# Reordering the kernel's opening: transposes, encoder groups, edge fields and low-half steps, with bank-release numbering to match

A Trainium2 kernel in raw Bass, reviewed for correctness before it was run.

## The reference

~~~python
import numpy as np
import jax
import jax.numpy as jnp
def _softmax(x, axis=-1):
    return jax.nn.softmax(x, axis=axis)
def _gelu(x):
    return jax.nn.gelu(x, approximate=True)
def _silu(x):
    return jax.nn.silu(x)
def _sigmoid(x):
    return jax.nn.sigmoid(x)
def _layernorm(x, axis=-1, eps=1e-05):
    m = jnp.mean(x, axis=axis, keepdims=True)
    v = jnp.var(x, axis=axis, keepdims=True)
    return (x - m) / jnp.sqrt(v + eps)
def _scatter_add(tgt, idx, src, axis=0):
    return tgt.at[idx].add(src)
def _segment_sum(src, seg, n):
    return jax.ops.segment_sum(src, seg, n)
kernel_name = 'mk_gnn_preln_d2_gnn_r8_d3d61d'
def setup_inputs(seed: int=0):
    np.random.seed(seed)
    _w = jnp.asarray
    def _rec_inputs():
        import jax
        import jax.numpy as jnp
        _gk = jax.random.key(seed)
        x = 0.5 + 0.2886 * jax.random.normal(jax.random.fold_in(_gk, 1), (1250, 1024), jnp.float32)
        src = jax.random.randint(jax.random.fold_in(_gk, 2), (20000,), 0, 1250, jnp.int32)
        dst = jax.random.randint(jax.random.fold_in(_gk, 3), (20000,), 0, 1250, jnp.int32)
        _o = jnp.argsort(dst, stable=True)
        src = src[_o]
        dst = dst[_o]
        edge_weight = jax.random.uniform(jax.random.fold_in(_gk, 12), (20000,), jnp.float32, 0.0, 0.999998)
        return (x, src, dst, edge_weight)
    x, src, dst, edge_weight = _rec_inputs()
    def _L0_gnn_setup():
        import jax, jax.numpy as jnp
        import numpy as np
        N_NODES = 6250
        N_EDGES = 100000
        IN_SIZE = 1024
        EMB = 500
        key = jax.random.key(seed)
        ks = jax.random.split(key, 9)
        x = jax.random.uniform(ks[0], (N_NODES, IN_SIZE), dtype=jnp.float32)
        edge_index = jax.random.randint(ks[1], (2, N_EDGES), 0, N_NODES, dtype=jnp.int32)
        edge_weight = jax.random.uniform(ks[2], (N_EDGES,), dtype=jnp.float32)
        s = 0.05
        wenc = jax.random.normal(ks[3], (EMB, IN_SIZE), dtype=jnp.float32) * s
        benc = jax.random.normal(ks[4], (EMB,), dtype=jnp.float32) * s
        wdec = jax.random.normal(ks[5], (IN_SIZE, EMB), dtype=jnp.float32) * s
        bdec = jax.random.normal(ks[6], (IN_SIZE,), dtype=jnp.float32) * s
        conv_weight = jax.random.normal(ks[7], (EMB, EMB), dtype=jnp.float32) * 0.1
        lin_weight = jax.random.normal(ks[8], (EMB, EMB), dtype=jnp.float32) * 0.1 + jnp.eye(EMB, dtype=jnp.float32)
        return {'x': x, 'edge_index': edge_index, 'edge_weight': edge_weight, 'wenc': wenc, 'benc': benc, 'wdec': wdec, 'bdec': bdec, 'conv_weight': conv_weight, 'lin_weight': lin_weight}
    _L0_gnn_all = _L0_gnn_setup()
    _L0_gnn_in = {k: v for k, v in _L0_gnn_all.items() if k in ('wenc', 'benc', 'wdec', 'bdec', 'conv_weight', 'lin_weight')}
    del _L0_gnn_all
    def _L1_gnn_setup():
        import jax, jax.numpy as jnp
        import numpy as np
        N = 2500
        E = 40000
        D_IN = 1024
        D_OUT = 1024
        key = jax.random.key(seed)
        k1, k2, k3, k4 = jax.random.split(key, 4)
        x = jax.random.normal(k1, (N, D_IN), dtype=jnp.float32)
        edge_index = jax.random.randint(k2, (2, E), 0, N, dtype=jnp.int64)
        W = jax.random.normal(k3, (D_OUT, D_IN), dtype=jnp.float32) * (1.0 / np.sqrt(D_IN))
        b = jax.random.normal(k4, (D_OUT,), dtype=jnp.float32) * 0.01
        return {'x': x, 'edge_index': edge_index, 'W': W, 'b': b}
    _L1_gnn_all = _L1_gnn_setup()
    _L1_gnn_in = {k: v for k, v in _L1_gnn_all.items() if k in ('W', 'b')}
    del _L1_gnn_all
    return {'x': x, 'src': src, 'dst': dst, 'edge_weight': edge_weight, 'L0_gnn_wenc': _L0_gnn_in['wenc'], 'L0_gnn_benc': _L0_gnn_in['benc'], 'L0_gnn_wdec': _L0_gnn_in['wdec'], 'L0_gnn_bdec': _L0_gnn_in['bdec'], 'L0_gnn_conv_weight': _L0_gnn_in['conv_weight'], 'L0_gnn_lin_weight': _L0_gnn_in['lin_weight'], 'L1_gnn_W': _L1_gnn_in['W'], 'L1_gnn_b': _L1_gnn_in['b']}
def reference(x, src, dst, edge_weight, L0_gnn_wenc, L0_gnn_benc, L0_gnn_wdec, L0_gnn_bdec, L0_gnn_conv_weight, L0_gnn_lin_weight, L1_gnn_W, L1_gnn_b):
    import jax
    import jax.numpy as jnp
    def _L0_gnn_ref(x, edge_index, edge_weight, wenc, benc, wdec, bdec, conv_weight, lin_weight):
        import jax, jax.numpy as jnp
        import numpy as np
        N_NODES = 6250
        N_EDGES = 100000
        IN_SIZE = 1024
        EMB = 500
        h = jax.nn.sigmoid(x @ wenc.T + benc)
        h2 = h @ conv_weight
        src, dst = (edge_index[0], edge_index[1])
        msgs = h2[src] * edge_weight[:, None]
        agg = jax.ops.segment_sum(msgs, dst, num_segments=x.shape[0])
        hout = agg + h @ lin_weight.T
        p = hout @ wdec.T + bdec
        return p
    def _L1_gnn_ref(x, edge_index, W, b):
        import jax, jax.numpy as jnp
        import numpy as np
        N = 2500
        E = 40000
        D_IN = 1024
        D_OUT = 1024
        num_nodes = x.shape[0]
        self_idx = jnp.arange(num_nodes, dtype=edge_index.dtype)
        ei = jnp.concatenate([edge_index, jnp.stack([self_idx, self_idx], axis=0)], axis=1)
        row, col = (ei[0], ei[1])
        h = jnp.einsum('nd,od->no', x, W) + b
        deg = jnp.zeros((num_nodes,), dtype=h.dtype).at[row].add(1.0)
        deg_inv_sqrt = deg ** (-0.5)
        norm = deg_inv_sqrt[row] * deg_inv_sqrt[col]
        msg = norm[:, None] * h[col]
        out = jax.ops.segment_sum(msg, row, num_segments=num_nodes)
        return out
    edge_index = jnp.stack([src, dst])
    h = jnp.maximum(_layernorm(x, axis=-1), 0.0)
    x = x + _L0_gnn_ref(h, edge_index, edge_weight, L0_gnn_wenc, L0_gnn_benc, L0_gnn_wdec, L0_gnn_bdec, L0_gnn_conv_weight, L0_gnn_lin_weight)
    h = jnp.maximum(_layernorm(x, axis=-1), 0.0)
    x = x + _L1_gnn_ref(h, edge_index, L1_gnn_W, L1_gnn_b)
    return x
_drawn_inputs = setup_inputs
def setup_inputs(seed=0):
    import zlib
    import numpy as np
    out = dict(_drawn_inputs(seed))
    spreads = {}
    factors = {'L0_gnn_benc': 2.943, 'L0_gnn_bdec': 8.0, 'L1_gnn_b': 64.0}
    for name, (base, spread) in spreads.items():
        noise = np.random.default_rng([zlib.crc32(name.encode()), seed]).standard_normal(out[name].shape)
        drawn = base * np.exp(spread * noise) if base else spread * noise
        out[name] = jnp.asarray(drawn.astype(out[name].dtype))
    for name, factor in factors.items():
        out[name] = (out[name] * factor).astype(out[name].dtype)
    return out
~~~

## The kernel before

This version passed the check below.

Parts that the change does not touch are left out, as marked.

~~~python
from contextlib import ExitStack
import concourse.bass as bass
from concourse import mybir
ALU = mybir.AluOpType
ACT = mybir.ActivationFunctionType
AX = mybir.AxisListType.X
F32 = mybir.dt.float32
F32R = mybir.dt.float32r
F16 = mybir.dt.float16
BF16 = mybir.dt.bfloat16
I32 = mybir.dt.int32
U32 = mybir.dt.uint32
NODES, D, F, EDGES = 1250, 1024, 500, 20000
P = 128
T = 10
KD = D // P
KF = 4
FP = KF * P
B = 2 * P
NB = 5
S = 500
NS = 3
W = 25
NW = NODES // W
WS = S // W
WC = W * T
SUB = 5
SD = W // SUB
KC = SD * T
ROWS = NODES // SD
EP = 125
RG = ROWS // EP
ALIGN = 16
ROW = 128
HC = EDGES // ALIGN // EP
CH = EDGES // EP
RING = 3
UNITS = 4
STG = 4
XBANKS = 6
LATE = 2
XRING = 6
WPARTS = 3
LAG = 2
SIGS = 4
FIRST = 6
AHEAD = 2
OPEN = 4.0
PAIR = 2
HSCALE = 1024.0
MAGIC = 12582912.0
EPS = 1e-5
KEY, SLO, W1, W2, W3 = range(5)
NODESP = P * T
HK = KD // 2
LEFTS = 4
ZCOLS = 2 * P * NB
PRODUCTS = (
# ... lines 59 to 66 left out
NP = len(PRODUCTS)
FINAL = {out: p for p, (_, _, out) in enumerate(PRODUCTS)}
CHAIN = {p: max([q for q in range(p) if PRODUCTS[q][1] == PRODUCTS[p][1]], default=None) for p in range(NP)}
LEFT_SUMS = {2: ((0, 0), (1, 0), (0, 0)), 4: ((0, 1), (0, 1), (0, 0)), 5: ((0, 0), (1, 1), (0, 0))}
RIGHTS = (
    (3, (0, 1), (0, 0)),
    (2, (1, 1), "before"),
    (6, (1, 0), "before"),
    (5, (1, 1), (0, 1)),
    (4, (1, 1), None),
    (0, (1, 0), None),
    (1, (0, 0), None),
)
NK = len(RIGHTS) - 2
RIGHT_AT = ((1, 2), (1, 13), (13, 14), (24, 24), (None, 25), (None, 34), (None, 36))
TRADES = ((0, 2), (1, None), (2, 3), (None, 4), (3, None), (4, 5), (None, 6))
def tile_rows(t):
    return min(P, NODES - P * t)
def feat_rows(f):
    return min(P, F - P * f)
def block_cols(b):
    return min(B, NODES - B * b)
def agg_cols(n):
    return min(S, NODES - S * n)
def schedule():
    def turn(b):
        return [("t", b, q) for q in range(KD // 2)]
    def statistics(b):
        return [("stats", 2 * b), ("stats", 2 * b + 1), ("var", 2 * b, 2 * b + 2), ("scale", 2 * b, 2 * b + 2)]
    def norms(b):
        return [("norm", 2 * b), ("norm", 2 * b + 1)]
    def encoder(b):
        return [("e", b, f) for f in range(KF)]
    def mix(*lists):
        return [s for _, _, s in sorted(((j + 0.5) / len(l), i, s) for i, l in enumerate(lists) for j, s in enumerate(l))]
    cut_we = [("cut", "we", k) for k in range(KD)]
    cut_wc = [("cut", "wc", k) for k in range(KF)]
    cut_wl = [("cut", "wl", k) for k in range(KF)]
    opening = [("swl", 0, f) for f in range(KF)]
    t0 = turn(0)
    lo = [("lo", *s) for s in t0]
    first, second, third = statistics(0), statistics(1), statistics(2)
    steps = first + second[:1] + [("starts",)] + norms(0)[:1] + second[1:2] + cut_we[:1] + norms(0)[1:] + cut_we[1:3]
    steps += t0[:1] + second[2:3] + t0[1:2] + lo[:2] + t0[2:3] + lo[2:3] + cut_we[3:6] + t0[3:] + lo[3:] + cut_we[6:]
    steps += [("parts",)] + second[3:] + norms(1)
    e, t1 = encoder(0), turn(1)
    dense = e[:2] + third[:1] + [("fields",)] + e[2:3] + t1[:1] + third[1:2] + t1[1:2] + third[2:3] + t1[2:] + third[3:] + e[3:]
    dense += norms(2) + [("idents",), ("edges",)]
    for b in range(1, NB):
        e = encoder(b)
        dense += e[:1] + (turn(b + 1) if b + 1 < NB else [])
        if b == NB - 2:
            dense += [("load", "wc")]
        if b + 2 < NB:
            dense += mix(e[1:], statistics(b + 2) + norms(b + 2))
        elif b + 1 < NB:
            dense += e[1:]
        else:
            dense += e[1:2] + mix(e[2:], cut_wc)
    dense += [("load", "wl")] + [("g", t) for t in range(4)] + mix(cut_wl, [("g", t) for t in range(4, T)]) + opening[:2]
    def due(w):
        return w + OPEN * (NW - w) / NW
    stream = [(0, ("hot", 0)), (0, ("hot", 1))]
    for w in range(NW):
        stream += [(due(w), ("win", w))]
        if w == WS + STG:
            stream += [(due(w), ("raw", 0))]
        if w + 2 < NW:
            stream += [(due(w), ("hot", w + 2))]
    begin = dense.index(("edges",)) + 1
    total, spent, late = sum(s[0] in ("e", "g", "swl") for s in dense[begin:]), 0, []
    for i, s in enumerate(dense + [("end",)]):
        while stream and i >= begin and (stream[0][0] * total <= spent * NW or s[0] == "end"):
            if stream[0][1] == ("hot", 0):
                steps += [("lo", *g) for g in late]
                late = []
            steps += [stream.pop(0)[1]]
            if len(late) > LAG:
                steps += [("lo", *late.pop(0))]
        if s[0] != "end":
            steps += [s]
            if i >= begin:
                spent += s[0] in ("e", "g", "swl")
        if s[0] in ("e", "g", "t", "edges"):
            late += [s]
        if len(late) > LAG:
            steps += [("lo", *late.pop(0))]
    steps += [("lo", *g) for g in late]
    steps += [("general",)]
    sums = list(range(T))
    for n in range(NS):
        if n:
            steps += [("swl", n, f) for f in range(KF)]
        units = [("unit", n, k) for k in range(T)]
        steps += units[:AHEAD] + (opening[2:] if n == 0 else [])
        for k in range(T):
            steps += units[k + AHEAD:k + AHEAD + 1]
            steps += [("sk", n, k)]
            if n == 0:
                steps += [("degree", k)] + ([("flip", k)] if k < T - 2 else [])
            if (n, k) == (1, 0):
                steps += [("degrees",), ("row",), ("flip", T - 2), ("flip", T - 1)]
            if n == 1 and k > 2:
                steps += [("rowsum", sums.pop(0)) for _ in range(1 if k in (4, 6) else 2) if sums]
            if n == NS - 1 and k % 2 and k > 1:
                steps += [("cut", "wd", k // 2 - 1)]
        if n + 1 < NS:
            steps += [("raw", n + 1)] + ([("load", "wd")] if n == 1 else [])
        steps += [("s", n)]
    for t in range(T):
# ... lines 177 to 181 left out
    shares = [("share", t) for t in range(T)]
    products = [(p, b) for p in range(NP) for b in range(NB)]
    for b in range(NB):
        for f in range(KD):
            steps += [("z", b, f)]
# ... lines 187 to 190 left out
            for i, (_, _, minus) in enumerate(RIGHTS):
                if minus and RIGHT_AT[i][0] == here:
                    steps += [("mix", i, k) for k in range(HK)]
            for i in range(len(RIGHTS)):
                if RIGHT_AT[i][1] == here:
                    steps += [("right", i, k) for k in range(HK)]
        steps += [("fold", b)]
        if b >= NB - LEFTS + 1:
            steps += [("left", *products[b - NB + LEFTS - 1])]
    steps += [("trade",)]
    for i, (p, b) in enumerate(products):
        steps += [("sum", *s) for s in products[i + LEFTS:i + LEFTS + 1] if s[0] in LEFT_SUMS]
        steps += [("left", *s) for s in products[i + LEFTS - 1:i + LEFTS]]
        steps += [("o", p, b)]
        if b == NB - 1 and p + 2 < NP:
            steps += [("fetch", p + 2)]
    return steps
def build(nc, x, edge_rows, heads_dst, nat_src, nat_dst, nat_w,
          wenc, benc, wdec, wconv, wlin, w1, b1, out):
    adj = nc.dram_tensor("adj_scratch", (P, NW, WC), F32).ap()
    rest = nc.dram_tensor("rest_scratch", (P, T, NODES), F16).ap()
    row = nc.dram_tensor("row_scratch", (T, P), F32).ap()
    kept = nc.dram_tensor("right_scratch", (NK, P, 2, HK, D // 2), F32).ap()
    STEPS = schedule()
    banks_of, before_in_bank, accs, frees, his, last, turns = {}, {}, {}, {}, {}, {}, {}
    def bank_for(g, first, n):
        i = turns.get((first, n), 0)
        turns[first, n] = i + 1
        banks_of[g] = first + i % n
        before_in_bank[g] = last.get(banks_of[g])
        last[banks_of[g]] = g
    dense = (0, XBANKS)
    for s in STEPS:
        if s[0] == "p":
            dense = (0, 8)
        if s[0] == "swl":
            bank_for(("s", s[1], s[2]), *dense)
        elif s[0] in ("t", "e", "g", "z", "edges"):
            bank_for(s, *dense)
        elif s[0] == "o":
            if CHAIN[s[1]] is None:
                bank_for(s, *dense)
            else:
                banks_of[s] = banks_of["o", CHAIN[s[1]], s[2]]
                last[banks_of[s]] = s
        elif s[0] == "p":
            for i in range(2):
                bank_for((*s, i), *dense)
        if s[0] in ("t", "e", "g", "z", "s", "p", "o", "edges"):
            parts = {"s": KF, "p": 2}.get(s[0])
            for g in [s] if parts is None else [(*s, i) for i in range(parts)]:
                accs[g] = len(accs)
                if s[0] != "z":
                    frees[g] = len(frees)
                if s[0] in ("t", "g", "s"):
                    his[g] = len(his)
    nth = {(p, b): p * NB + b for p in range(NP) for b in range(NB)}
    sums = {s: i + 1 for i, s in enumerate([s for s in STEPS if s[0] in ("fold", "sum")])}
    mixes = {s[1:]: i + 1 for i, s in enumerate([s for s in STEPS if s[0] == "mix"])}
    made = {p: i for i, (p, _, _) in enumerate(RIGHTS)}
    cuts = {s: i for i, s in enumerate([s for s in STEPS if s[0] == "cut"])}
    with ExitStack() as ctx:
        base = (nc.sbuf_base + 31) // 32 * 32
        def at(name, shape, dt, off):
            n = 1
            for s in shape[1:]:
                n *= s
            assert base + off + n * (2 if dt in (F16, BF16) else 4) <= nc.sbuf_usable_end, name
            return nc.alloc_sbuf_tensor_at(name, shape, dt, offset=base + off)
        def sem(name):
            return ctx.enter_context(nc.semaphore(name))
        top = [0]
        def small(name, shape, dt):
            n = 1
            for s in shape[1:]:
                n *= s
            off = top[0]
            top[0] += (n * (2 if dt in (F16, BF16) else 4) + 31) // 32 * 32
            return at(name, shape, dt, off)
        kkey = small("kkey", [128, ROWS, 2], BF16)
        skey = small("skey", [128, ROWS, 2], BF16)
        wq = small("wq", [128, ROWS, WPARTS, 2], BF16)
        iota_s = small("iota_s", [128, 128], BF16)
        a2_rest = at("a2_rest", [P, T, B], F16, 0)
        dis_row = at("dis_row", [P, NODESP], F32, 0)
        assert top[0] >= T * B * 2
        iota_k = small("iota_k", [128, WC], BF16)
        ident = small("ident", [128, 128], F32)
        ident16 = small("ident16", [128, 128], F16)
        identb = small("identb", [128, 128], BF16)
# ... lines 281 to 306 left out
        R_HT = (top[0] + 31) // 32 * 32
        R_C = R_HT + 40000
        R_H0T = R_HT + 4 * KD * ZCOLS + 4 * 8192 + 1024
        R_STG = R_H0T + 32768
        R_RAW = R_STG + 4000 + SIGS * B * 4
        R_G = R_RAW + 20000
        R_OX = R_G + 40960
        R_X = R_OX + (RING * SUB * (256 + 8 * KC) + 31) // 32 * 32
        R_END = R_X + 4 * 4096
# ... lines 316 to 323 left out
        we = [at(f"we{i}", [P, KD, F], F32R, R_G + 16000 * i) for i in range(2)]
        h0 = [at(f"h0_{i}", [P, D], F32, R_X + 4096 * i if i < 4 else R_G + 32768 + 4096 * (i - 4)) for i in range(XRING)]
        edges = at("edges", [EP, RG, 3, ROW], I32, R_RAW)
        er = [at(f"er{i}", [EP, RG, ROW], F32, R_RAW + 3072 + 1024 * i) for i in range(5)]
        fld = at("fld", [EP, 5, RG, ROW], BF16, R_RAW + 3072 + 1024 * 5)
        heads_i = at("heads_i", [EP, HC], I32, R_RAW + 10752)
        heads = at("heads", [EP, HC], F32, R_RAW + 10880)
        firsts = at("firsts", [EP, ROWS], F16, R_RAW + 11008)
# ... lines 332 to 357 left out
        right = [[both[i][:, j, :, :] for j in range(2)] for i in range(2)]
        second, whole = [[at(f"{n}{i}", [P, HK, D // 2], F32, right_at + 16384 * i + 8192 * j) for i in range(2)]
                        for j, n in enumerate(("second", "whole"))]
        left_at = R_H0T + 20480
        left = [at(f"left{j}", [P, LEFTS, HK, P], F32R, left_at + 2048 * LEFTS * j) for j in range(2)]
# ... lines 363 to 369 left out
        bank = [ctx.enter_context(nc.psum_tensor(f"bank{i}", [128, 512], F32)) for i in range(8)]
        wbank = bank[XBANKS:]
        heads_in = sem("heads_in")
        heads_ready = sem("heads_ready")
        before_ready = sem("before_ready")
# ... lines 375 to 379 left out
        we_in = [sem(f"we_in{i}") for i in range(2)]
        w1_in = [sem(f"w1_in{i}") for i in range(len(RIGHTS))]
        kept_out = [sem(f"kept_out{i}") for i in range(NK)]
        kept_in = {p: sem(f"kept_in{p}") for p in range(2, NP)}
# ... lines 384 to 396 left out
        iotas = sem("iotas")
        idents = sem("idents")
        vec = sem("vec")
        blank = sem("blank")
# ... lines 401 to 459 left out
            eng.wait_ge(acc_ready, accs[g] + 1)
        def hi_done(eng, g):
            eng.wait_ge(hi_ready, his[g] + 1)
        def read_done(eng, g):
            if g[0] == "z":
                eng.wait_ge(zs_ready, KD * g[1] + g[2] + 1)
            else:
                eng.wait_ge(bank_free, frees[g] + 1)
        def cut_done(eng, name, k):
            eng.wait_ge(cut_ready[name], k + 1)
        def cut_lo(eng, ops, s):
            raw_w, parts = cut_of[s[1]]
            eng.wait_ge(cut_hi, cuts[s] + 1)
            ops.tensor_tensor(parts[1][:, s[2], :], raw_w[:, s[2], :], parts[0][:, s[2], :].bitcast(F32),
                              ALU.subtract).then_inc(cut_ready[s[1]], 1)
        def loaded(eng, name, k):
            eng.wait_ge(we_in[k * 2 // KD] if name == "we" else cut_in[name], 16)
        def side(b, place):
            t, h = place
            return zs[:, HK * h:HK * (h + 1), P * (2 * b + t):P * (2 * b + t + 1)]
        def slot_of(i):
            return (i + 1) % 2
        def left_free(eng, p, b):
            i = nth[p, b] - LEFTS
            if i >= 0:
                acc_done(eng, ("o", i // NB, i % NB))
        @block.sync
        def _(sp):
            def rows(a, t):
                return a[P * t:P * t + tile_rows(t), :]
            def load_raw(n, done):
                sp.dma_start(raw[:, 0:agg_cols(n) // W, :, :].rearrange("p w s d -> p w (s d)"),
                             adj[:, WS * n:WS * n + agg_cols(n) // W, :]).then_inc(done, 16)
            sp.dma_start(heads_i[:], heads_dst).then_inc(heads_in, 16)
            for t in range(XRING):
                sp.dma_start(h0[t][0:tile_rows(t), :], rows(x, t)).then_inc(x_in[t], 16)
                if t == 3:
                    for i in range(2):
                        ks = slice(KD // 2 * i, KD // 2 * (i + 1))
                        sp.dma_start(cut_of["we"][0][:, ks, :], wenc.rearrange("(k p) f -> p k f", p=P)[:, ks, :]).then_inc(we_in[i], 16)
            sp.dma_start(benc_c[:], benc).then_inc(benc_in, 16)
            for s in STEPS:
                if s[0] == "win":
                    w = s[1]
                    sp.wait_ge(stage_ready, w + 1)
                    sp.dma_start(adj[:, w, :], stage[:, w % STG, :]).then_inc(stage_out[w % STG], 16)
                elif s[0] == "general":
                    for i in range(STG):
                        sp.wait_ge(stage_out[i], 16 * len(range(i, NW, STG)))
                    sp.wait_ge(missed_ready, 1)
                    m = sp.value_load(missed[0:1, 0:1], min_val=0, max_val=1)
                    with sp.If(m != 0):
                        for i, a in enumerate((nat_src, nat_dst)):
                            sp.dma_start(gen_i[i][:], a).then_inc(gen_in, 16)
                        sp.dma_start(gen[0][:], nat_w).then_inc(gen_in, 16)
                        sp.wait_ge(gen_out, 16 * 2 * NW)
                        sp.wait_ge(gen_deg, NW + 1)
                        sp.wait_ge(raw_in[0], 16)
                        load_raw(0, raw_again)
                    sp.wait_ge(stage_ready, NW)
                elif s[0] == "t" and s[2] == KD // 2 - 1:
                    acc_done(sp, s)
                    for t in range(2 * s[1] + XRING, min(2 * s[1] + XRING + 2, T)):
                        sp.dma_start(h0[t % XRING][0:tile_rows(t), :], rows(x, t)).then_inc(x_in[t], 16)
                elif s == ("load", "wc"):
                    acc_done(sp, ("t", NB - 1, KD // 2 - 1))
                    sp.dma_start(cut_of["wc"][0][:], wconv.rearrange("(k p) f -> p k f", p=P)).then_inc(cut_in["wc"], 16)
                elif s == ("load", "wl"):
                    acc_done(sp, ("e", NB - 1, KF - 1))
                    sp.dma_start(cut_of["wl"][0][:], wlin.rearrange("(k p) f -> p k f", p=P)).then_inc(cut_in["wl"], 16)
                elif s[:2] == ("load", "w1"):
                    def fourth(h):
                        return w1[512 * h[0]:512 * (h[0] + 1), 512 * h[1]:512 * (h[1] + 1)].rearrange("(k p) f -> p k f", p=P)
                    def bring(i):
                        _, first, minus = RIGHTS[i]
                        sp.dma_start(whole[slot_of(i)][:], fourth(first)).then_inc(w1_in[i], 16)
                        if minus and minus != "before":
                            sp.dma_start(second[slot_of(i)][:], fourth(minus)).then_inc(w1_in[i], 16)
                    acc_done(sp, ("p", T - 1, 1))
                    for i in range(2):
# ... lines 540 to 548 left out
                elif s[0] == "fetch":
                    p = s[1]
                    acc_done(sp, ("o", p - 2, NB - 1))
                    sp.dma_start(both[p % 2][:].bitcast(F32), kept[made[p]]).then_inc(kept_in[p], 16)
                elif s[0] == "raw":
                    n = s[1]
                    if n:
                        sp.wait_ge(unit_ready, T * n)
                    else:
                        for i in range(STG):
                            sp.wait_ge(stage_out[i], 16 * len(range(i, WS, STG)))
                    load_raw(n, raw_in[n])
                elif s[0] == "row":
# ... lines 562 to 588 left out
                elif s[0] == "layer1":
# ... lines 590 to 592 left out
                    with sp.If(m != 0):
                        for b in range(NB):
                            if b:
                                sp.wait_ge(rest_used, b)
# ... lines 597 to 608 left out
        def _(pool):
            def iota(o, pattern, first, step):
                nc.gpsimd.iota(o, pattern, base=first, channel_multiplier=step,
                               allow_small_or_imprecise_dtypes=True).then_inc(iotas, 1)
            iota(lane[:], [[1, 128]], 0, 0)
# ... lines 614 to 624 left out
            for s in STEPS:
                if s[0] == "starts":
                    pool.wait_ge(starts_ready, 1)
                    for j in range(RG):
                        nc.gpsimd.indirect_dma_start(edges[:, j, :, :].rearrange("p f e -> p (f e)"), None, edge_rows,
                                                     bass.IndirectOffsetOnAxis(ap=start[:, j:j + 1], axis=0)).then_inc(rows_in, 16)
                    nc.gpsimd.memset(hT[0][96:128, KF - 1, :].bitcast(F32), 1.0).then_inc(bias_rows, 1)
# ... lines 632 to 634 left out
                elif s[0] == "var":
                    t0, t1 = s[1:]
                    pool.wait_ge(var_ready, t0 // 2 + 1)
                    nc.gpsimd.tensor_tensor(std[:, t0:t1], dis[:, t0:t1], minus_half[:, 0:t1 - t0], ALU.pow).then_inc(power_ready, 1)
                elif s[0] == "general":
                    pool.wait_ge(missed_ready, 1)
                    m = pool.value_load(missed[0:1, 0:1], min_val=0, max_val=1)
                    with pool.If(m != 0):
                        pool.wait_ge(stage_ready, NW)
                        nc.gpsimd.memset(dacc[:], 0.0).then_inc(gen_deg, 1)
                        with pool.Fori(0, NW) as w:
                            pool.wait_ge(gen_deg, w + 1)
                            pool.wait_ge(gen_stage, 3 * w + 3)
                            nc.gpsimd.tensor_tensor(dacc[:], dacc[:], stage[:, 1, :], ALU.add).then_inc(gen_deg, 1)
                        pool.wait_ge(gen_deg, NW + 1)
                    pool.wait_ge(stage_ready, NW)
                elif s == ("load", "w1"):
                    acc_done(pool, ("p", T - 1, 1))
                    nc.gpsimd.memset(zs[:, :, NODES:ZCOLS], 0.0).then_inc(pad_ready, 1)
                elif s[0] == "z" and s[2] == 0:
                    b = s[1]
                    m = pool.value_load(missed[0:1, 0:1], min_val=0, max_val=1)
                    with pool.If(m != 0):
                        acc_done(pool, ("z", b - 1, KD - 1) if b else ("p", T - 1, 1))
                        pool.wait_ge(rest_sums, 1)
                        nc.gpsimd.dma_start(a2_rest[:, :, 0:block_cols(b)], rest[:, :, B * b:B * b + block_cols(b)]).then_inc(rest_again, 16)
                        pool.wait_ge(rest_again, 16 * (b + 1))
                    pool.wait_ge(stage_ready, NW)
                elif s[0] == "share":
                    t = s[1]
                    n = tile_rows(t)
                    pool.wait_ge(bt_ready, t + 1)
                    pool.wait_ge(h1_ready, T)
                    nc.gpsimd.tensor_tensor(x1[t][0:n, :], x1[t][0:n, :], bt[0:n, :], ALU.add).then_inc(xo_ready, 1)
        @block.scalar
        def _(act):
            act.wait_ge(iotas, 11)
            nc.scalar.activation(csum[:, 0:1], epsc[:], ACT.Sigmoid)
            act.wait_ge(heads_in, 16)
            nc.scalar.activation(heads[:], heads_i[:], ACT.Copy, bias=-0.5, scale=-1.0).then_inc(heads_ready, 1)
            act.wait_ge(heads_ready, 1)
            for c in range(HC):
                ins = nc.scalar.activation(before[:, c, :], firsts[:], ACT.Sign, bias=heads[:, c:c + 1])
            ins.then_inc(before_ready, 1)
            for s in STEPS:
                if s[0] == "norm":
                    t = s[1]
                    n = tile_rows(t)
                    act.wait_ge(rstd_ready, t // 2 + 1)
                    nc.scalar.activation(h0[t % XRING][0:n, :], h0[t % XRING][0:n, :], ACT.Relu, bias=nbias[0:n, t:t + 1],
                                         scale=rstd[0:n, t:t + 1]).then_inc(relu_ready, 1)
                elif s[0] == "roots1":
                    t = s[1]
                    n = tile_rows(t)
                    act.wait_ge(mv_ready, T + t + 1)
                    nc.scalar.activation(std[0:n, t:t + 1], mv[0:n, t:t + 1, 1], ACT.Sqrt, bias=epsc[0:n, :]).then_inc(std_ready, 1)
                elif s[0] == "degrees":
                    act.wait_ge(deg_sums, 1)
                    nc.scalar.activation(dsq[:], deg[:], ACT.Sqrt).then_inc(dsq_ready, 1)
                elif s[0] == "cut":
                    raw_w, parts = cut_of[s[1]]
                    loaded(act, s[1], s[2])
                    nc.scalar.copy(parts[0][:, s[2], :], raw_w[:, s[2], :]).then_inc(cut_hi, 1)
                elif s[0] == "t":
                    b, q = s[1:]
                    n = block_cols(b)
                    if b >= 2:
                        acc_done(act, ("e", b - 2, KF - 1))
                    acc_done(act, s)
                    nc.scalar.copy(h0T[b % 2][0][:, 2 * q:2 * q + 2, 0:n],
# ... lines 705 to 718 left out
                elif s[0] == "g":
# ... lines 720 to 722 left out
                    nc.scalar.copy(g_[0][0:n, t, :], bank[banks_of[s]][0:n, 0:F]).then_inc(hi_ready, 1)
                elif s[0] == "parts":
                    act.wait_ge(rows_in, 16 * RG)
                    sf, df, a = [e[:] for e in er[0:3]]
                    nc.scalar.copy(fld[:, W1, :, :], edges[:, :, 2, :].bitcast(F32))
                    nc.scalar.activation(a, edges[:, :, 0, :], ACT.Copy, bias=-(P - 1) / (2.0 * P), scale=1.0 / P)
                    nc.scalar.copy(df, edges[:, :, 1, :])
                    nc.scalar.copy(sf, edges[:, :, 0, :]).then_inc(parts_ready, 1)
                elif s[0] == "edges":
                    act.wait_ge(cap_acc, 1)
                    for o, i, c in ((kkey[:], 0, 0), (skey[:], 0, ROWS), (wq[:, :, 0, :], 1, 0), (wq[:, :, 1, :], 1, ROWS)):
# ... lines 734 to 743 left out
                elif s[0] == "general":
                    act.wait_ge(missed_ready, 1)
                    m = act.value_load(missed[0:1, 0:1], min_val=0, max_val=1)
                    with act.If(m != 0):
                        for i in range(STG):
                            act.wait_ge(stage_out[i], 16 * len(range(i, NW, STG)))
                        act.wait_ge(stage_ready, NW)
                        with act.Fori(0, NW) as w:
# ... lines 752 to 767 left out
                elif s[0] == "unit":
# ... lines 769 to 773 left out
                    if u == 0:
                        acc_done(act, ("e", NB - 1, KF - 1))
                    c = agg_cols(n)
                    nc.scalar.copy(units[0][:, u % UNITS, 0:c].rearrange("p (w d) -> p w d", d=W),
# ... lines 778 to 800 left out
                elif s[0] == "left":
# ... lines 802 to 805 left out
                    elif p in LEFT_SUMS:
                        act.wait_ge(summed, sums["sum", p, b])
                    else:
                        act.wait_ge(zs_ready, KD * (b + 1))
                    if b == NB - 1:
                        act.wait_ge(pad_ready, 1)
                    nc.scalar.copy(left[0][:, nth[p, b] % LEFTS, :, :], side(b, PRODUCTS[p][0])).then_inc(left_hi, 1)
                elif s[0] == "right":
                    i, k = s[1:]
                    if (i, k) in mixes:
                        act.wait_ge(mixed, mixes[i, k])
                    else:
                        act.wait_ge(w1_in[i], 16)
                    nc.scalar.copy(right[slot_of(i)][0][:, k, :], whole[slot_of(i)][:, k, :]).then_inc(right_hi, 1)
# ... lines 820 to 828 left out
        def _(dve):
# ... lines 830 to 835 left out
            def divide(o, tmp, a, n):
                link(v.tensor_scalar(tmp, a, 1.0 / n, -(n - 1) / (2.0 * n), ALU.mult, ALU.add))
                link(v.tensor_scalar(o, tmp, MAGIC, MAGIC, ALU.add, ALU.subtract))
            def statistics(t, src, n, rows):
                for i in range(2):
                    if n > 1 and i == 0:
# ... lines 842 to 853 left out
            dve.wait_ge(iotas, 2)
            v.tensor_scalar(ident[:], lane[:], pcol[:], None, ALU.is_equal).then_inc(idents, 1)
            dve.wait_ge(iotas, 4)
            for s in STEPS:
                if s[0] == "stats":
                    t = s[1]
                    n = tile_rows(t)
                    dve.wait_ge(x_in[t], 16)
                    statistics(t, h0[t % XRING][0:n, :], t, n)
                elif s[0] == "starts":
                    dve.wait_ge(starts_acc, 1)
                    link(v.tensor_scalar(start_f[:], wbank[1][0:EP, 2 * ROWS + 2:2 * ROWS + 2 + RG], EP * HC / 2.0 - 1.0, 0.0, ALU.add, ALU.max))
                    v.tensor_copy(start[:], start_f[:]).then_inc(starts_ready, 1)
                elif s[0] == "idents":
                    dve.wait_ge(iotas, 11)
                    v.tensor_scalar(ident16[:], lane[:], pcol[:], None, ALU.is_equal)
                    v.tensor_scalar(identb[:], lane[:], pcol[:], None, ALU.is_equal).then_inc(idents, 1)
                elif s[0] == "var":
                    t0, t1 = s[1:]
                    dve.wait_ge(iotas, 11)
                    dve.wait_ge(mv_ready, t1)
                    v.tensor_scalar(dis[:, t0:t1], mv[:, t0:t1, 1], EPS, None, ALU.add).then_inc(var_ready, 1)
                elif s[0] == "scale":
                    t0, t1 = s[1:]
                    y, q, var = std[:, t0:t1], dsq[:, t0:t1], dis[:, t0:t1]
                    dve.wait_ge(power_ready, t0 // 2 + 1)
                    link(v.scalar_tensor_tensor(q, y, -0.5, y, ALU.mult, ALU.mult))
                    link(v.tensor_tensor(q, q, var, ALU.mult))
                    link(v.scalar_tensor_tensor(rstd[:, t0:t1], q, 1.5, y, ALU.add, ALU.mult))
                    v.scalar_tensor_tensor(nbias[:, t0:t1], mv[:, t0:t1, 0], -1.0, rstd[:, t0:t1], ALU.mult, ALU.mult).then_inc(rstd_ready, 1)
                elif s[0] == "cut":
                    cut_lo(dve, v, s)
                elif s[0] == "fields":
                    dve.wait_ge(parts_ready, 1)
                    wt = edges[:, :, 2, :].bitcast(F32)
                    sf, df, a, b, r = [e[:] for e in er]
                    f = [fld[:, i, :, :] for i in range(5)]
# ... lines 891 to 900 left out
                    v.scalar_tensor_tensor(f[KEY], a, 1.0, sf, ALU.add, ALU.mult).then_inc(fields_ready, 1)
                elif s == ("lo", "edges"):
                    s = s[1:]
                    acc_done(dve, s)
# ... lines 905 to 907 left out
                elif s[0] == "hot":
# ... lines 909 to 922 left out
                    v.tensor_tensor(o_key[:, r, :, 1:, :].rearrange("p w n (c i) -> p w n c i", i=2), key.unsqueeze(2).broadcast_to(shape),
                                    wq[:, ws, :, :].unsqueeze(3).broadcast_to(shape), ALU.mult).then_inc(pair_ready, 1)
                elif s[:2] == ("lo", "t"):
                    s = s[1:]
                    b, q = s[1:]
# ... lines 928 to 1148 left out
        def _(pe):
            def take(g):
# ... lines 1151 to 1154 left out
                return bank[banks_of[g]]
            def product(o, lhs, rhs, first, last):
                pe.matmul(o, lhs[0], rhs[0], start=first, stop=False, skip_group_check=True)
                pe.matmul(o, lhs[0], rhs[1], start=False, stop=False, skip_group_check=True)
                return pe.matmul(o, lhs[1], rhs[0], start=False, stop=last, skip_group_check=True)
            def layer1_z(o, b, f, tiles, parts):
                c = block_cols(b)
                for k in tiles:
# ... lines 1163 to 1174 left out
                return ins
            def layer1(parts):
                for s in STEPS[STEPS.index(("layer1",)) + 1:]:
                    if s[0] == "bias":
                        if len(parts) > 1:
# ... lines 1180 to 1182 left out
                            for b in range(NB):
                                pe.wait_ge(rest_in, 16 * (b + 1))
                                for k in range(T):
                                    n = tile_rows(k)
                                    for t in range(2 * b, 2 * b + 2):
                                        ins = pe.matmul(o[0:tile_rows(t), 2 * t:2 * t + 2],
                                                        a2_rest[0:n, k, P * (t - 2 * b):P * (t - 2 * b) + tile_rows(t)],
                                                        dis16[0:n, k, :], start=(b == 0 and k == 0 and t == 0), stop=(k == T - 1),
                                                        skip_group_check=True)
                                ins.then_inc(rest_used if b < NB - 1 else rest_sums, 1)
                            pe.wait_ge(cb_ready, 1)
                    elif s[0] == "z":
# ... lines 1195 to 1230 left out
            for s in STEPS:
                if s[0] == "edges":
                    pe.wait_ge(fields_ready, 1)
                    pe.wait_ge(idents, 2)
                    for i, (o, c) in enumerate(((wbank[0], 0), (wbank[0], ROWS), (wbank[1], 0), (wbank[1], ROWS), (take(s), 0))):
                        for j in range(RG):
# ... lines 1237 to 1298 left out
                elif s[0] == "general":
                    pe.wait_ge(missed_ready, 1)
                    m = pe.value_load(missed[0:1, 0:1], min_val=0, max_val=1)
                    with pe.If(m != 0):
                        def pair(k, first):
                            pe.wait_ge(gen_pair, k + 1)
                            key, o = gen_key[:], wbank[0]
# ... lines 1306 to 1308 left out
                            ins.then_inc(gen_used, 1)
                        def counted(k, first):
                            pe.wait_ge(gen_pair, k + NW * CH + 1)
                            pe.matmul(wbank[0][:, 0:WC], gen_src[0][:], gen_key[:], start=first, stop=False,
# ... lines 1313 to 1371 left out
def kernel(**inputs):
# ... lines 1373 to 1395 left out
    args = [nc.dram_tensor(n, v.shape, mybir.dt.from_np(v.dtype), kind="ExternalInput").ap() for n, v in arrays.items()]
    out = nc.dram_tensor("out", (NODES, D), F32, kind="ExternalOutput").ap()
# ... lines 1398 to 1401 left out
~~~

## The change

The opening of the schedule is rearranged so that no engine idles while the first node blocks are normalised, transposed and encoded. Identity tiles are built first, block 1 is transposed between the encoder groups of block 0, and the edge-field work moves later. The low-half steps are placed by hand, so a bank's release number now follows the order of the `lo` steps rather than the order of the groups. The small `heads_dst` load moves to ScalarE's own DMA queue, so that it no longer sits in front of the `x` loads.

~~~diff
--- before.py
+++ after.py
@@ -96,34 +96,35 @@
     def norms(b):
         return [("norm", 2 * b), ("norm", 2 * b + 1)]
     def encoder(b):
         return [("e", b, f) for f in range(KF)]
+    def lo(*groups):
+        return [("lo", *g) for g in groups]
     def mix(*lists):
         return [s for _, _, s in sorted(((j + 0.5) / len(l), i, s) for i, l in enumerate(lists) for j, s in enumerate(l))]
     cut_we = [("cut", "we", k) for k in range(KD)]
     cut_wc = [("cut", "wc", k) for k in range(KF)]
     cut_wl = [("cut", "wl", k) for k in range(KF)]
     opening = [("swl", 0, f) for f in range(KF)]
-    t0 = turn(0)
-    lo = [("lo", *s) for s in t0]
+    t0, t1, e = turn(0), turn(1), encoder(0)
     first, second, third = statistics(0), statistics(1), statistics(2)
-    steps = first + second[:1] + [("starts",)] + norms(0)[:1] + second[1:2] + cut_we[:1] + norms(0)[1:] + cut_we[1:3]
-    steps += t0[:1] + second[2:3] + t0[1:2] + lo[:2] + t0[2:3] + lo[2:3] + cut_we[3:6] + t0[3:] + lo[3:] + cut_we[6:]
-    steps += [("parts",)] + second[3:] + norms(1)
-    e, t1 = encoder(0), turn(1)
-    dense = e[:2] + third[:1] + [("fields",)] + e[2:3] + t1[:1] + third[1:2] + t1[1:2] + third[2:3] + t1[2:] + third[3:] + e[3:]
-    dense += norms(2) + [("idents",), ("edges",)]
+    steps = [("idents",)] + first + [("starts",), second[0], norms(0)[0], second[1], norms(0)[1]] + cut_we[:3]
+    steps += t0[:2] + lo(t0[0]) + [second[2], t0[2]] + lo(t0[1]) + [t0[3]] + lo(t0[2]) + cut_we[3:6] + [second[3], cut_we[6]]
+    steps += lo(t0[3]) + [cut_we[7]] + norms(1)
+    steps += [third[0], e[0], e[1], t1[0], ("parts",), third[1], t1[1], third[2]] + t1[2:] + lo(e[0]) + norms(2)[:1] + lo(t1[0])
+    steps += [third[3]] + lo(e[1]) + [e[2], ("fields",)] + lo(e[2], t1[1], t1[2]) + [e[3]] + lo(t1[3]) + norms(2)[1:]
+    dense = [("edges",)]
     for b in range(1, NB):
-        e = encoder(b)
-        dense += e[:1] + (turn(b + 1) if b + 1 < NB else [])
+        eb = encoder(b)
+        dense += eb[:1] + (turn(b + 1) if b + 1 < NB else [])
         if b == NB - 2:
             dense += [("load", "wc")]
         if b + 2 < NB:
-            dense += mix(e[1:], statistics(b + 2) + norms(b + 2))
+            dense += mix(eb[1:], statistics(b + 2) + norms(b + 2))
         elif b + 1 < NB:
-            dense += e[1:]
+            dense += eb[1:]
         else:
-            dense += e[1:2] + mix(e[2:], cut_wc)
+            dense += eb[1:2] + mix(eb[2:], cut_wc)
     dense += [("load", "wl")] + [("g", t) for t in range(4)] + mix(cut_wl, [("g", t) for t in range(4, T)]) + opening[:2]
     def due(w):
         return w + OPEN * (NW - w) / NW
     stream = [(0, ("hot", 0)), (0, ("hot", 1))]
@@ -133,9 +134,9 @@
             stream += [(due(w), ("raw", 0))]
         if w + 2 < NW:
             stream += [(due(w), ("hot", w + 2))]
     begin = dense.index(("edges",)) + 1
-    total, spent, late = sum(s[0] in ("e", "g", "swl") for s in dense[begin:]), 0, []
+    total, spent, late = sum(s[0] in ("e", "g", "swl") for s in dense[begin:]), 0, [e[3]]
     for i, s in enumerate(dense + [("end",)]):
         while stream and i >= begin and (stream[0][0] * total <= spent * NW or s[0] == "end"):
             if stream[0][1] == ("hot", 0):
                 steps += [("lo", *g) for g in late]
@@ -239,12 +240,14 @@
         if s[0] in ("t", "e", "g", "z", "s", "p", "o", "edges"):
             parts = {"s": KF, "p": 2}.get(s[0])
             for g in [s] if parts is None else [(*s, i) for i in range(parts)]:
                 accs[g] = len(accs)
-                if s[0] != "z":
+                if s[0] in ("s", "p", "o"):
                     frees[g] = len(frees)
                 if s[0] in ("t", "g", "s"):
                     his[g] = len(his)
+        elif s[0] == "lo":
+            frees[s[1:]] = len(frees)
     nth = {(p, b): p * NB + b for p in range(NP) for b in range(NB)}
     sums = {s: i + 1 for i, s in enumerate([s for s in STEPS if s[0] in ("fold", "sum")])}
     mixes = {s[1:]: i + 1 for i, s in enumerate([s for s in STEPS if s[0] == "mix"])}
     made = {p: i for i, (p, _, _) in enumerate(RIGHTS)}
@@ -489,9 +492,8 @@
                 return a[P * t:P * t + tile_rows(t), :]
             def load_raw(n, done):
                 sp.dma_start(raw[:, 0:agg_cols(n) // W, :, :].rearrange("p w s d -> p w (s d)"),
                              adj[:, WS * n:WS * n + agg_cols(n) // W, :]).then_inc(done, 16)
-            sp.dma_start(heads_i[:], heads_dst).then_inc(heads_in, 16)
             for t in range(XRING):
                 sp.dma_start(h0[t][0:tile_rows(t), :], rows(x, t)).then_inc(x_in[t], 16)
                 if t == 3:
                     for i in range(2):
@@ -667,8 +669,9 @@
                     pool.wait_ge(h1_ready, T)
                     nc.gpsimd.tensor_tensor(x1[t][0:n, :], x1[t][0:n, :], bt[0:n, :], ALU.add).then_inc(xo_ready, 1)
         @block.scalar
         def _(act):
+            act.dma_start(heads_i[:], heads_dst).then_inc(heads_in, 16)
             act.wait_ge(iotas, 11)
             nc.scalar.activation(csum[:, 0:1], epsc[:], ACT.Sigmoid)
             act.wait_ge(heads_in, 16)
             nc.scalar.activation(heads[:], heads_i[:], ACT.Copy, bias=-0.5, scale=-1.0).then_inc(heads_ready, 1)
~~~

## The check

The check is the build for the chip, then a run in the instruction-level simulator with its race detector on. The run must end, and the outputs must be finite and agree with the reference within bounds. The ways it can end:

A. it passes
B. a data race: two accesses to the same memory (SBUF, PSUM or DRAM) that nothing orders, a PSUM bank conflict among them
C. a semaphore race: a wait that different increments can meet, or an increment or clear that is not ordered with a wait and can change what the wait sees
D. deadlock or hang: instructions wait on each other for ever, whether the build finds the cycle, the simulator stops, or the run times out
E. NaN or inf turns up in an output or on the way
F. wrong values: finite, but they differ from the reference by more than the check allows
G. a read of memory that was never written or still holds another tile's data, or an access out of bounds
H. the build refuses the kernel: no space, an operand or instruction that the hardware rules do not allow, or a check of the builder such as low-precision accumulation
I. the chip stops the program with an error

## The review, before the run

All engines walk one `STEPS` list. The main risks are a step dropped or doubled, a wait on something later in the list, and a semaphore index that no longer matches the order of its increments.

**Completeness.** Each of these appears once:
- `t0[0..3]`, `t1[0..3]`, `e[0..3]`
- `cut_we` as 0-2, 3-5, 6, 7
- `first`, `second[0..3]`, `third[0..3]`
- the six norms, `idents`, `starts`, `parts`, `fields`, `edges`

Every early group has one `lo`. `e[3]` gets its own through `late = [e[3]]`. Renaming the loop variable to `eb` keeps `e` as block 0's encoder. At `("hot", 0)` the list `late` is `[e[3], edges]`, and both are flushed, as before.

**Release numbers (least trusted place).** `bank_free` is one counter, and `read_done` waits for `frees[g] + 1`. The `lo` order is now t0[0..3] = 0-3, e0 = 4, t1[0] = 5, e1 = 6, e2 = 7, t1[1..3] = 8-10, e3 = 11, edges = 12. Group order would have put t1[0] at 6, so the old numbering would now be wrong. `frees[s[1:]] = len(frees)` follows VectorE's own order. The `s`, `p` and `o` groups still number at their own steps, and all of those come after the last `lo`. This assumes the hidden `lo` branches make the only increments for t, e, g and edges. The old numbering needed the same thing. Within a block, t and e releases remain monotonic, so waiting for the last one still covers the rest.

**Banks.** With six banks, t0 takes 0-3, e0 takes 4, e1 takes 5, t1 takes 0-3, e2 takes 4, e3 takes 5 and edges takes 0. Each reuse needs the previous holder's `lo`. t1[q] needs lo t0[q], e2 needs lo e0, e3 needs lo e1 and edges needs lo t1[0]. Each of these stands earlier in the list. Then e(1,0) takes 1 and t2 takes 2-5, which need t1[1], t1[2], t1[3], e2 and e3. All of those are released by then.

**Deadlock.** `norms(2)[:1]` stands before `third[3]`, so ScalarE waits for `rstd_ready` 3 from a later VectorE step. Before that step VectorE has only lo e0 and lo t1[0]. Both need ScalarE work that precedes norm 4. GpSimd's `var` needs only `var_ready` 3, so there is no cycle.
- norm 2 needs scale(2,4), which precedes cut 6 on VectorE.
- cut 3-5 on VectorE needs ScalarE's copies after t0[3], which need only TensorE and the weight load.
- `fields` needs `parts`, and `parts` needs the gather that GpSimd issues after `starts`. The order holds.

**Early `idents`.** It waits for `iotas` 11, which ScalarE also awaits before its own loop. The visible `ident16` and `identb` have their own `small` space. The count rises monotonically on VectorE, so TensorE's wait for 2 stays valid.

**Heads load.** `act.dma_start(...).then_inc(heads_in, 16)` goes through a hardware-descriptor queue, which the Trainium skill's DMA page allows from ScalarE. Plain int32, no cast. The same engine waits for 16 before reading `heads_i`.

**Buffer reuse.** `h0T[0]` is rewritten only after `acc_done(act, ("e", b - 2, KF - 1))`. e(0,3) still precedes t2. The four `sig` slots need lo e0 before e(1,0), and that holds. `edges`, `er`, `fld` and `heads` are disjoint: 3072 + 5·1024 + 2560 ends at 10752. `parts` still precedes `fields` and `edges`. The `wbank[1]` start counts are read by VectorE before `fields_ready`, and TensorE's next write into that bank waits for that.

**Counters.** `mv_ready`, `var_ready`, `power_ready`, `rstd_ready`, `relu_ready`, `cut_hi`, `hi_ready` and `acc_ready` all keep their ascending order.

**Numerics.** The arithmetic does not change, only its order across engines. The remaining doubt is a hidden line that relies on the old step order.

A 88%, B 3%, C 2%, D 4%, E 0.5%, F 1%, G 0.5%, H 0.5%, I 0.5%

Forecast: A

## The result

The version passed the check. It also gave the right result on a Trainium2 chip.

## An earlier try

An earlier version of this change failed with a data race:

~~~text
PsumBankConflict: PSUM bank conflict (core 0): Activation READ(bank5) and the earlier PE WRITE(bank5) both use PSUM bank 5, partitions 0-31, and nothing orders them: the earlier instruction is PE instruction #88 and engine Activation is only synchronized with PE instructions through #84. Two engines may not access one 2048-byte PSUM bank within the same 32-partition quadrant at the same time, reads included and whether or not their bytes overlap (here partitions 0-127 on PE and 0-127 on Activation): the bank is one single-ported RAM per partition and the hardware does not arbitrate. On trn2 the NEFF runs to completion and NRT reports TRAINIUM_NC_ERROR_TYPE_PSUM_COLLISION (NRT_EXEC_COMPLETED_WITH_ERR, code 1004), a colliding read can return corrupted data and a colliding Activation or DVE write is mostly dropped; measured for every pairing of a PE write, an Activation read or write and a DVE read or write in one block, clean across quadrants and across banks. Order the two with a semaphore wait, or put them on different banks. (neuron-cc's scheduler fences such pairs, in a pass concourse does not run; Tile serializes the accesses to each PSUM bank.)
[cut]
~~~

From that version to this one:

~~~diff
--- before.py
+++ after.py
@@ -91,32 +91,32 @@
 def schedule():
     def turn(b):
         return [("t", b, q) for q in range(KD // 2)]
     def statistics(b):
         return [("stats", 2 * b), ("stats", 2 * b + 1), ("var", 2 * b, 2 * b + 2), ("scale", 2 * b, 2 * b + 2)]
     def norms(b):
         return [("norm", 2 * b), ("norm", 2 * b + 1)]
     def encoder(b):
         return [("e", b, f) for f in range(KF)]
+    def lo(*groups):
+        return [("lo", *g) for g in groups]
     def mix(*lists):
         return [s for _, _, s in sorted(((j + 0.5) / len(l), i, s) for i, l in enumerate(lists) for j, s in enumerate(l))]
     cut_we = [("cut", "we", k) for k in range(KD)]
     cut_wc = [("cut", "wc", k) for k in range(KF)]
     cut_wl = [("cut", "wl", k) for k in range(KF)]
     opening = [("swl", 0, f) for f in range(KF)]
-    def lo(*groups):
-        return [("lo", *g) for g in groups]
     t0, t1, e = turn(0), turn(1), encoder(0)
     first, second, third = statistics(0), statistics(1), statistics(2)
     steps = [("idents",)] + first + [("starts",), second[0], norms(0)[0], second[1], norms(0)[1]] + cut_we[:3]
     steps += t0[:2] + lo(t0[0]) + [second[2], t0[2]] + lo(t0[1]) + [t0[3]] + lo(t0[2]) + cut_we[3:6] + [second[3], cut_we[6]]
     steps += lo(t0[3]) + [cut_we[7]] + norms(1)
-    steps += [third[0], e[0], t1[0], e[1], ("parts",), third[1], t1[1], third[2]] + t1[2:] + lo(e[0]) + norms(2)[:1] + lo(t1[0])
+    steps += [third[0], e[0], e[1], t1[0], ("parts",), third[1], t1[1], third[2]] + t1[2:] + lo(e[0]) + norms(2)[:1] + lo(t1[0])
     steps += [third[3]] + lo(e[1]) + [e[2], ("fields",)] + lo(e[2], t1[1], t1[2]) + [e[3]] + lo(t1[3]) + norms(2)[1:]
     dense = [("edges",)]
     for b in range(1, NB):
         eb = encoder(b)
         dense += eb[:1] + (turn(b + 1) if b + 1 < NB else [])
         if b == NB - 2:
             dense += [("load", "wc")]
         if b + 2 < NB:
             dense += mix(eb[1:], statistics(b + 2) + norms(b + 2))
@@ -235,22 +235,24 @@
                 banks_of[s] = banks_of["o", CHAIN[s[1]], s[2]]
                 last[banks_of[s]] = s
         elif s[0] == "p":
             for i in range(2):
                 bank_for((*s, i), *dense)
         if s[0] in ("t", "e", "g", "z", "s", "p", "o", "edges"):
             parts = {"s": KF, "p": 2}.get(s[0])
             for g in [s] if parts is None else [(*s, i) for i in range(parts)]:
                 accs[g] = len(accs)
-                if s[0] != "z":
+                if s[0] in ("s", "p", "o"):
                     frees[g] = len(frees)
                 if s[0] in ("t", "g", "s"):
                     his[g] = len(his)
+        elif s[0] == "lo":
+            frees[s[1:]] = len(frees)
     nth = {(p, b): p * NB + b for p in range(NP) for b in range(NB)}
     sums = {s: i + 1 for i, s in enumerate([s for s in STEPS if s[0] in ("fold", "sum")])}
     mixes = {s[1:]: i + 1 for i, s in enumerate([s for s in STEPS if s[0] == "mix"])}
     made = {p: i for i, (p, _, _) in enumerate(RIGHTS)}
     cuts = {s: i for i, s in enumerate([s for s in STEPS if s[0] == "cut"])}
     with ExitStack() as ctx:
         base = (nc.sbuf_base + 31) // 32 * 32
         def at(name, shape, dt, off):
             n = 1
~~~

## Which parts matter

Each of these was run through the same check:

- the change without its part at lines 493 to 671 (from `sp.dma_start(heads_i[:], heads_dst).then_inc(heads_in, 16)`) of the kernel before: passed the check

## Why

**Accumulator order.** The earlier try decides this place. It had `e[0], t1[0], e[1]` where this version has `e[0], e[1], t1[0]`. Six banks rotate: t0 takes 0-3, e0 takes 4, and in that try t1[0] took bank 5, the bank in the message. ScalarE waits for a group through `eng.wait_ge(acc_ready, accs[g] + 1)`, with `accs` numbered in step order. There e0 was 4, t1[0] was 5 and e1 was 6, so the wait for t1[0] was 6.

The message says ScalarE was "only synchronized with PE instructions through #84", while the write was #88. Counts from visible constants fit one reading:
- t0 is 4 groups of 4 transposes, which makes 16.
- One encoder group is 3 matmuls for each of `KD` = 8 tiles, which makes 24.
- If `starts` is `HC` × `RG` = 20 matmuls, then `starts`, t0, e0 and e1 end at 20 + 16 + 48 = 84, and t1[0] is #85 to #88.

That would mean TensorE runs block 0's e0 and e1 as a pair before t1[0], whatever stands between them in the list. Later blocks would not be paired so: both passing versions list transposes between e(b,0) and e(b,1) for b = 1 to 3. The sixth increment is then e1's, and it satisfies the wait meant for t1[0]. TensorE's encoder lines and the `starts` lines are left out, so this is an inference. The kernel before also kept `e[:2]` together. With e0 = 4, e1 = 5 and t1[0] = 6, the numbering fits either execution order.

**Release order.** `read_done` waits for `frees[g] + 1` on one counter. `frees[s[1:]] = len(frees)` now numbers at the `lo` step: t0 0-3, e0 4, t1[0] 5, e1 6, e2 7, t1[1..3] 8-10, e3 11, edges 12. Under the old rule in this order, e1 would be 5 and t1[1], t1[2], t1[3] would be 7, 8, 9. Each of those waits would be one increment short. For example, the wait for e1 (bank 5, next taken by e3) would be met by the release of t1[0]. That combination was not run.

The later `s`, `p` and `o` groups still number at their own steps. This is consistent because every printed `lo` is emitted before `("general",)` and those groups follow it. The group `e[3]` has no hand-placed `lo`. `late = [e[3]]` supplies it, and dropping it would leave e3 without a `frees` entry.

**Banks.** In this version e0 takes 4, e1 takes 5, t1 takes 0-3, e2 takes 4, e3 takes 5 and edges takes 0. Each reuse finds the previous holder's `lo` earlier in the list.

**No cycle.** `norms(2)[:1]` precedes `third[3]`. ScalarE there waits for VectorE's scale. VectorE has only `lo(e[0])` and `lo(t1[0])` in between, and both depend on ScalarE work placed before that norm.

**Heads load.** `act.dma_start(heads_i[:], heads_dst).then_inc(heads_in, 16)` is followed on the same engine by `act.wait_ge(heads_in, 16)` before the read. The change without this part also passed, so for this check the move is neither needed nor harmful.

**Not settled.** The earlier try and this version differ in two ways: the position of e[1] and the release numbering. No run separates them. The printed conflict fits the first, and nothing shown demonstrates the second failing. The pass supports the assumption that each hidden `lo` branch increments `bank_free` exactly once.

## On a chip

The version gave the right result on a Trainium2 chip, so the values are settled for that run. The Trainium skill's PSUM page ties a bank collision to accesses in the same cycle, so an unordered pair that did not overlap in a run would leave no trace, and one good run would not by itself prove the ordering; the race detector's pass covers that side. Whether the new order is faster is shown by nothing here.

## The review in hindsight

The forecast was right. The step that decided it was writing out the `lo` order as release numbers ("t0[0..3] = 0-3, e0 = 4, t1[0] = 5, e1 = 6 ...") and then matching every bank reuse to an earlier `lo`. Noting that group order "would have put t1[0] at 6" showed that the old numbers no longer match the order of the releases. The waits left short would be those for e1 and t1[1..3]; the one for t1[0] would only come later than needed. No run tested this.

There is one gap. "All engines walk one `STEPS` list" does not by itself say that each engine also executes in list order. "`acc_ready` all keep their ascending order" was asserted in a line, without enumeration; for this version nothing contradicts it. The earlier try failed at an ordering that rests on that counter: its ScalarE read was ordered only through #84, four instructions short of the write. The counts suggest that TensorE finishes e0 and e1 before t1[0].

The lines that would show this are left out, so the gap is no blame. The visible hints were `e[:2]` kept together in the kernel before and perhaps the constant `PAIR = 2`, whose use is not printed. The review did close on the right doubt: "a hidden line that relies on the old step order".

## What to carry to other kernels

When one counter serves many groups, number each wait by the order in which the incrementing engine actually performs the increments. Recheck that order whenever steps are moved. Do it separately for the accumulate-done and the bank-release counters, because one engine may pair or defer groups that the list keeps apart. In a conflict report, comparing the last synchronised instruction number with per-group instruction counts can show which group's increment met the wait.
